# A change to a kernel

A Trainium2 kernel in raw Bass. Each change is traced through the code before it is run; then its result is given, and at the end why.

## The kernel

This version passes the check below. Parts that the changes do not touch are left out, as marked.

~~~python
from contextlib import ExitStack
import numpy as np
import concourse.bass as bass
from concourse import mybir
P = 128
D = 256
KH = D // P
WIDE = D + 16
PAIR = 2 * P
RING = 32
HALF = RING // 2
AHEAD = HALF // 2
TWO = 2
QUARTER = RING // 4
FOUR = 4
GROUP = 4
XBUFS = 8
BW = 2
SUPER = 18
COLS = 2 * SUPER
THIRDS = 3
SPAN = COLS // THIRDS
PARTS = 6
HEADS = 4
WIDTH = COLS // PARTS
# ... lines 26 to 34 stand in the diff
    pairs = -(-n_edges // PAIR)
    rounds = -(-pairs // RING)
    return pairs, rounds, rounds * RING, -(-(rounds + 1) * RING // P)
def list_sizes(n_nodes, n_edges):
    buckets = -(-n_nodes // (BW * P))
# ... lines 40 to 42 left out
def gnn(nc, x, src, dst, edge_weight, w1, b1, w2, b2, gamma, beta, eps_gin, w3, lists, stage_dram, z_dram, x1_dram, out):
    f32, i32, bf16 = mybir.dt.float32, mybir.dt.int32, mybir.dt.bfloat16
    ALU = mybir.AluOpType
    ACT = mybir.ActivationFunctionType
    AX = mybir.AxisListType
    ds = bass.ds
    N, E = x.shape[0], src.shape[0]
    NT = -(-N // P)
# ... lines 51 to 53 left out
    NBK, SPARE, ENTRIES = list_sizes(N, E)
    NB1 = NBK + 1
    NS = -(-NP // SUPER)
    FORE = NS // 2
    CHUNKS = E // P + 2 * NBK
    BLOCKS = -(-(-(-CHUNKS // (2 * RING)) * (2 * RING)) // P)
    BUCKET = BW * P
    assert NT == NBK * BW and NS * SUPER <= ROWS and NBK + COLS * P // SLOTS <= P and 2 * NS + 4 == NT and (-(-CHUNKS // (2 * RING)) + 1) * RING <= ROWS + RING
    assert RING == 32 and BATCH == 8 and NT % 2 == 0 and GROUP * XBUFS <= RING
    TURNS = 3 * 2 * -(-NB // 4)
    NG = -(-NT // GROUP)
    DUOS = NT // 2
# ... lines 66 to 71 stand in the diff
        def sb(name, shape, dt):
            return ctx.enter_context(nc.sbuf_tensor(name, shape, dt))
        def sem(name):
            return ctx.enter_context(nc.semaphore(name))
        x_pair = sb("x_pair", [P, 2, 2, D], f32)
        z_pair = sb("z_pair", [P, 2, KH, 2 * P], f32)
        ring_rows = sb("ring", [P, RING, 2, WIDE], f32)
        ring = ring_rows[:, :, :, 0:D]
        summands = ring_rows[:, :, :, 0:D + 1]
        ring_self = ring_rows[:, :, :, D]
        srcT = sb("srcT", [P, ROWS + RING, 2], i32)
# ... lines 83 to 98 left out
        bucket_i = sb("bucket_i", [P, COLS], i32)
        local_i = sb("local_i", [P, COLS], i32)
# ... lines 101 to 134 left out
        chunk_row_i = sb("chunk_row_i", [P, BLOCKS], i32)
# ... lines 136 to 138 left out
        first_pair = sb("first_pair", [P, NB1], f32)
        batches_i = sb("batches_i", [1, 3, NBK], i32)
        rounds_i = sb("rounds_i", [1, 2], i32)
        table2 = sb("table2", [1, NBK, 6], mybir.dt.uint16)
        work = sb("work", [P, WORK], f32)
        zero_row = sb("zero_row", [P, D], f32)
        all_ones = work[:, 3200:3200 + P]
        idx = sb("idx", [P, RING, 2], i32)
        ident = sb("ident", [P, P], f32)
# ... lines 148 to 184 left out
        x_group = ring_flat[:, XBUFS * GROUP * D:2 * XBUFS * GROUP * D].rearrange("p (g t d) -> p g t d", g=XBUFS, t=GROUP)
# ... lines 186 to 191 left out
        ps = ctx.enter_context(nc.psum_tensor("ps", [P, 8, 512], f32))
        acc = [ps[:, b, 0:D] for b in range(2)]
        acc_wide = [ps[:, b, 0:D + 1] for b in range(2)]
        p_aggT = ps[:, 2, :]
        p_hid = ps[:, 3, :]
        p_out = ps[:, 4, :]
        p_pack = ps[:, 5, 0:2 * SLOTS]
        p_rank = ps[:, 0, D + 1:D + 1 + (THIRDS + 1) * NB1].rearrange("p (q j) -> p q j", j=NB1)
        flat = ps[:, 6:8, :].rearrange("p b n -> p (b n)")
# ... lines 201 to 206 left out
        bucket_nodes = flat[:, 0:BUCKET]
        p_base = flat[:, rest:rest + THIRDS * NB1].rearrange("p (q j) -> p q j", j=NB1)
        rest += THIRDS * NB1
        p_packed = flat[:, rest:rest + 2 * COLS].rearrange("p (f c) -> p f c", f=2)
        assert rest + 2 * COLS <= 1024
        p_counts = ps[0:1, 5, 0:2 * NT]
        p_unsorted = ps[:, 6, 0:1]
# ... lines 214 to 217 left out
        of_run = work[:, at_of_run:at_values].rearrange("p (b c n) -> p b c n", b=PARTS, n=P)
        values = work[:, at_values:at_values + PARTS * WIDTH * P].rearrange("p (b c n f) -> p b c n f", b=PARTS, n=SLOTS, f=2)
        assert at_values + PARTS * WIDTH * P == WORK and NS * 2 * SLOTS <= WORK
        all_runs = work[:, 0:NS * 2 * SLOTS].rearrange("p (s n) -> p s n", s=NS)
# ... lines 222 to 227 stand in the diff
        w2T = wT[:, :, :].rearrange("p r c -> p (r c)")
        acc2 = [ps[:, b, :] for b in range(2)]
        p_sumT = ps[:, 2:4, :]
        p_conv = ps[:, 4:6, :]
        at_ones = 2 * BW * D
        ones2 = work[:, at_ones:at_ones + (ALONE + 1) * 2 * BUCKET].rearrange("p (b c n) -> p b c n", c=2, n=BUCKET)
# ... lines 234 to 236 left out
        assert at_ones + (ALONE + 1) * 2 * BUCKET <= 8704 and 8704 + KH * D <= WORK
        x1_bucket = ones_flat[:, 0:8 * BW * D].rearrange("p (i t d) -> p i t d", t=BW, d=D)
        diagonal = ones_flat[:, 8 * BW * D:8 * BW * D + 2 * BW * P].rearrange("p (b t n) -> p b t n", b=2, t=BW)
        summed2 = work[:, 0:BW * D].rearrange("p (t d) -> p t d", t=BW)
        sumT = work[:, BW * D:2 * BW * D].rearrange("p (t k n) -> p t k n", t=BW, k=KH)
        one_list = NB * PAIR
        as_list = lambda of, at: of[:, at:at + one_list].rearrange("p (b e) -> p b e", b=NB)
        src_i = as_list(ring_f, HALF * 2 * WIDE).bitcast(i32)
        src_f = as_list(ring_f, HALF * 2 * WIDE + one_list)
        dst_i = as_list(ones_flat, 0).bitcast(i32)
        next_i = as_list(ones_flat, one_list).bitcast(i32)
# ... lines 248 to 250 left out
        assert NS * 2 * SLOTS + 2 * one_list <= WORK
# ... lines 252 to 290 left out
        s_zn = sem("s_zn")
        s_zn_high = sem("s_zn_high")
        s_znT = sem("s_znT")
        s_xbuf = [sem(f"s_xbuf{i}") for i in range(XBUFS)]
        s_zbuf = [sem(f"s_zbuf{i}") for i in range(XBUFS)]
        s_xin = sem("s_xin")
        s_u = sem("s_u")
# ... lines 298 to 310 left out
        s_values = sem("s_values")
        s_quarter = sem("s_quarter")
        s_packed = sem("s_packed")
        s_kept = sem("s_kept")
# ... lines 315 to 330 stand in the diff
        s_onehot2 = sem("s_onehot2")
        s_added2 = sem("s_added2")
        s_bucket_nodes = sem("s_bucket_nodes")
        s_acc2 = sem("s_acc2")
# ... lines 335 to 347 left out
        s_passed = {e.engine: sem(f"s_passed_{n}") for n, e in (("dve", nc.vector), ("sp", nc.sync), ("pool", nc.gpsimd), ("act", nc.scalar), ("pe", nc.tensor))}
        block = ctx.enter_context(nc.Block())
        def entry(eng, j, columns):
            _, values = nc.values_load_multi_w_load_instructions(
                table[0:1, ds(j, 1), columns].rearrange("a t f -> a (t f)"), engines=[eng.engine], min_val=0, max_val=MOST,
                skip_runtime_bounds_check_because=IN_RANGE)
            return values
        def entry2(eng, j):
            _, values = nc.values_load_multi_w_load_instructions(
                table2[0:1, ds(j, 1), :].rearrange("a t f -> a (t f)"), engines=[eng.engine], min_val=0, max_val=ROWS,
                skip_runtime_bounds_check_because=IN_RANGE2)
            return values
        N_INDICES = -(-BLOCKS // 4)
        FIRST_SLOT = XBUFS - (NG - XBUFS) % XBUFS
        def slot_of(g):
            return (g + FIRST_SLOT) & (XBUFS - 1)
        def x_tile(g, t):
            return x_group[:, ds(slot_of(g), 1), t, :].rearrange("p a d -> p (a d)")
        def stand(eng):
            eng.sem_inc(s_passed[eng.engine], 1)
# ... lines 368 to 370 left out
        assert MOST < 1 << 16
        @block.sync
        def _(sp):
            def edges(to, of, count, at, s):
# ... lines 375 to 377 left out
                if full:
                    sp.dma_start(to[:, 0:full, :], of[at:at + full * P * PAIR].rearrange("(b p e) -> p b e", p=P, e=PAIR)).then_inc(s, 16)
                    n += 1
                if rows % P:
                    sp.dma_start(to[0:rows % P, full, :], of[at + full * P * PAIR:at + rows * PAIR].rearrange("(p e) -> p e", e=PAIR)).then_inc(s, 16)
                    n += 1
                if rest:
                    sp.dma_start(to[rows % P:rows % P + 1, rows // P, 0:rest], of[at + rows * PAIR:at + count].rearrange("(p e) -> p e", p=1)).then_inc(s, 16)
# ... lines 386 to 395 left out
            for h in range(2):
                begin = h * HALF if h else AHEAD
                sp.dma_start(idx[:, begin:(h + 1) * HALF, :], srcT[:, begin:(h + 1) * HALF, :]).then_inc(s_idx[h], 16)
            sp.dma_start(x_pair[:, 0, :, :], x[0:2 * P, :].rearrange("(t p) d -> p t d", p=P)).then_inc(s_x_pair, 16)
            sp.wait_ge(s_zero, 1)
# ... lines 401 to 406 stand in the diff
                with sp.Fori(0, n_sweeps) as sweep:
                    with sp.Fori(0, ROUNDS) as i:
                        r = sweep * ROUNDS + i
                        for g in range(4):
# ... lines 411 to 413 left out
                            sp.sem_inc(s_landed, QUARTER)
                            if g % 2 == 1:
                                h = g // 2
                                sp.dma_start(idx[:, h * HALF:(h + 1) * HALF, :],
                                             srcT[:, ds((i + 1) * RING + h * HALF, HALF), :]).then_inc(s_idx[h], 16)
                                sp.dma_start(self_next[:, h * HALF:(h + 1) * HALF, :],
                                             selfT[:, ds((i + 1) * RING + h * HALF, HALF), :]).then_inc(s_idx[h], 16)
# ... lines 421 to 424 left out
            sp.sem_inc(s_followed, 1)
            def load_group(g):
                at, size = slot_of(g), GROUP if g < NG - 1 else LG
                rows = min(N - g * GROUP * P, size * P) // size
                sp.wait_ge(s_zkept, 16 * -(-(g * GROUP + size) // 2))
                sp.dma_start(z_group[:, at, 0:size // 2, :, :].rearrange("p m f n -> p (m f n)"),
                             z_dram[g, :, 0:size // 2, :].rearrange("p m n -> p (m n)")).then_inc(s_zbuf[g % XBUFS], 16)
                sp.dma_start(x_group[0:rows, at, 0:size, :].rearrange("p t d -> p (t d)"),
                             x[g * GROUP * P:g * GROUP * P + rows * size, :].rearrange("(p t) d -> p (t d)", t=size)).then_inc(s_xbuf[g % XBUFS], 16)
                return 16
            want, total = {}, [0] * XBUFS
            def ask(g):
                total[g % XBUFS] += load_group(g)
                want[g] = total[g % XBUFS]
            def ready(g):
                if g < NG:
                    sp.wait_ge(s_zbuf[g % XBUFS], 16 * (g // XBUFS + 1))
                    sp.wait_ge(s_xbuf[g % XBUFS], want[g])
                    sp.sem_inc(s_xin, 1)
            sp.wait_ge(s_acc, NT)
            for g in range(min(XBUFS, NG)):
                ask(g)
            for g in range(5):
                ready(g)
# ... lines 449 to 474 stand in the diff
            nc.gpsimd.memset(src_i[:, NB - 1, :], 0).then_inc(s_fill, 1)
            nc.gpsimd.memset(dst_i[:, NB - 1, :], BIG).then_inc(s_fill, 1)
            nc.gpsimd.memset(next_i[:, NB - 1, :], BIG).then_inc(s_fill, 1)
            nc.gpsimd.memset(w_f[:, NB - 1, :], 0.0).then_inc(s_fill, 1)
            nc.gpsimd.memset(srcT[:, ROWS:ROWS + RING, :], 0).then_inc(s_fill, 1)
            nc.gpsimd.iota(part_i[:, :], pattern=[[0, 1]], base=0, channel_multiplier=1).then_inc(s_iota, 1)
            nc.gpsimd.iota(iota_i, pattern=[[1, BUCKET]], base=0, channel_multiplier=0).then_inc(s_iota, 1)
            nc.gpsimd.iota(limit_i, pattern=[[P, NT + 1]], base=0, channel_multiplier=0).then_inc(s_iota, 1)
            nc.gpsimd.iota(chunk_at_i[:, :], pattern=[[P, BLOCKS]], base=0, channel_multiplier=1).then_inc(s_iota, 1)
            nc.gpsimd.iota(col_i[:, :, :], pattern=[[1, SPAN], [-1, SPAN]], base=0, channel_multiplier=0).then_inc(s_iota, 1)
            nc.gpsimd.iota(sweep_i[:, :], pattern=[[PADP, NT + 1]], base=0, channel_multiplier=0).then_inc(s_iota, 1)
            def gather(q, c):
                nc.gpsimd.indirect_dma_start(
                    out=ring[:, q, c, :], out_offset=None, in_=x,
                    in_offset=bass.IndirectOffsetOnAxis(ap=idx[:, q, c:c + 1], axis=0)).then_inc(s_gathered[q // QUARTER], 16)
            def selves_of(q, of):
                nc.gpsimd.tensor_copy(ring_self[:, q:q + QUARTER, :], of[:, q:q + QUARTER, :]).then_inc(s_selfed, 1)
            pool.wait_ge(s_first, 16)
            for h in range(2):
                for q in range(h * HALF, (h + 1) * HALF):
                    if q in (AHEAD, HALF):
# ... lines 496 to 498 left out
                    if q == HALF - 1:
# ... lines 500 to 502 left out
                    elif q > HALF and (q + 1) % QUARTER == 0:
# ... lines 504 to 506 left out
            with pool.Fori(1, n_sweeps * ROUNDS) as r:
                for h in range(2):
                    pool.wait_ge(s_idx[h], r * 32 + 16)
                    stand(pool)
                    for q in range(h * HALF, (h + 1) * HALF):
                        if q % FOUR == 0:
                            pool.wait_ge(s_entered, r * RING + (q - RING + FOUR + 1))
# ... lines 514 to 520 left out
            def put_run(n, h):
                nc.gpsimd.indirect_dma_start(
                    out=lists, out_offset=bass.IndirectOffsetOnAxis(ap=target[:, n:n + 1], axis=0),
                    in_=all_runs[:, n, :], in_offset=None).then_inc(s_run[h], 16)
# ... lines 525 to 533 left out
                put_run(FORE + i, 1)
            pool.wait_ge(s_run[0], 16 * FORE)
            pool.wait_ge(s_run[1], 16 * (NS - FORE))
            pool.wait_ge(s_chunks, 1)
            for b in range(BLOCKS):
# ... lines 539 to 564 stand in the diff
            def setup(ins):
                done[0] += 1
                ins.then_inc(s_setup, 1)
            def sync():
                dve.wait_ge(s_setup, done[0])
# ... lines 570 to 572 left out
            nc.vector.memset(zero_row[:, :], 0.0).then_inc(s_zero, 1)
# ... lines 574 to 582 left out
            setup(nc.vector.tensor_scalar(ident[:, :], iota_f[:, 0:P], part_f[:, 0:1], None, ALU.is_equal))
            setup(nc.vector.tensor_scalar(after_bf[:, :], iota_f[:, 0:P], part_f[:, 0:1], None, ALU.is_gt))
            setup(nc.vector.tensor_scalar(run_offset[:, :], part_f[:, :], float(SLOTS), None, ALU.mult))
# ... lines 586 to 667 left out
            nc.vector.tensor_scalar(self_term[:, :], ident[:, :], eps1_col[:, 0:1], None, ALU.mult).then_inc(s_const, 1)
# ... lines 669 to 672 left out
            def members(k):
# ... lines 674 to 677 left out
                nc.vector.tensor_scalar(bucket_i[:, :], src_k, 8, None, ALU.arith_shift_right).then_inc(s_sort, 1)
                nc.vector.tensor_scalar(local_i[:, :], src_k, BUCKET - 1, None, ALU.bitwise_and).then_inc(s_sort, 1)
                nc.vector.tensor_scalar(pad[:, :], dst_k, float(BIG), None, ALU.is_ge).then_inc(s_sort, 1)
# ... lines 681 to 692 left out
                nc.vector.tensor_tensor(member, p_bucket.unsqueeze(2).to_broadcast([P, COLS, NBK]),
                                        iota_f[:, 0:NBK].unsqueeze(1).to_broadcast([P, COLS, NBK]), ALU.is_equal).then_inc(s_sort, 1)
# ... lines 695 to 711 left out
            def places(k, fore):
# ... lines 713 to 716 left out
                def reduced(q):
                    nc.vector.tensor_reduce(place_f[:, q * SPAN:(q + 1) * SPAN], p_sel, AX.X, ALU.add).then_inc(s_sort, 1)
                nc.vector.tensor_reduce(within[:, :].rearrange("p (q a) -> p q a", q=THIRDS), p_same, AX.X, ALU.add).then_inc(s_sort, 1)
                dve.wait_ge(s_ranks_f, k + 1)
                total = ranks_f[:, THIRDS, :]
                nc.vector.tensor_scalar(runs_i[:, :], total, float(SLOTS - 1), None, ALU.add).then_inc(s_sort, 1)
                after(k, n0 + 2)
                nc.vector.tensor_scalar(runs_i[:, :], runs_i[:, :], 6, None, ALU.arith_shift_right).then_inc(s_sort, 1)
# ... lines 725 to 732 left out
                else:
                    nc.vector.tensor_scalar(first_slot[:, :], run_at[:, :], float(SLOTS), None, ALU.mult).then_inc(s_sort, 1)
# ... lines 735 to 737 left out
                nc.vector.tensor_tensor(shifted[:, 1:NB1 + 1], filled[:, :], first_slot[:, :], ALU.subtract).then_inc(s_sort, 1)
                after(k, n0 + 8)
                of_third(0)
                nc.vector.tensor_tensor(jump[:, :], shifted[:, 1:NB1 + 1], shifted[:, 0:NB1], ALU.subtract).then_inc(s_sort, 1)
# ... lines 742 to 763 left out
                nc.vector.tensor_scalar(parts_i[:, 0, :], place_i[:, :], 6, None, ALU.arith_shift_right).then_inc(s_sort, 1)
# ... lines 765 to 775 left out
            def keyed(k, parts, tile=None):
                found = None
                for q in parts:
# ... lines 779 to 781 left out
                    nc.vector.tensor_tensor(slot_is[:, q % 2, :, :], p_iota[:, 0:SLOTS].unsqueeze(1).to_broadcast([P, WIDTH, SLOTS]),
                                            current[:, 1, mine].unsqueeze(2).to_broadcast([P, WIDTH, SLOTS]), ALU.is_equal).then_inc(s_slot_is, 1)
# ... lines 784 to 833 left out
            nc.vector.tensor_copy(selfT[:, PADP:PADP + RING, :], selfT[:, 0:RING, :]).then_inc(s_selves, 1)
# ... lines 835 to 839 left out
            def bucket_regions():
                after(NS, 0)
                setup(nc.vector.tensor_scalar(region_i[:, :], filled[:, :], float(2 * SLOTS + PAIR - 1), None, ALU.add))
                setup(nc.vector.tensor_scalar(pairs_i[:, :], filled[:, :], float(PAIR - 1), None, ALU.add))
                sync()
                setup(nc.vector.tensor_scalar(region_i[:, :], region_i[:, :], 8, None, ALU.arith_shift_right))
                setup(nc.vector.tensor_scalar(pairs_i[:, :], pairs_i[:, :], 8, None, ALU.arith_shift_right))
# ... lines 847 to 851 left out
                setup(nc.vector.tensor_tensor(first_pair[:, :], pairs_to[:, :], pairs_i[:, :], ALU.subtract))
                sync()
                setup(nc.vector.tensor_scalar(begin_row[:, :], begin_row[:, :], 2.0, 2.0, ALU.mult, ALU.add))
                setup(nc.vector.tensor_scalar(first_chunk[:, :], first_pair[:, :], 2.0, None, ALU.mult))
                sync()
            def run_targets():
                setup(nc.vector.tensor_scalar(shifted[:, 1:NBK + 1], begin_row[:, 0:NBK], float(P), None, ALU.mult))
                setup(nc.vector.memset(shifted[:, NB1:NB1 + 1], 0.0))
                sync()
                setup(nc.vector.tensor_tensor(jump[:, :], shifted[:, 1:NB1 + 1], shifted[:, 0:NB1], ALU.subtract))
                sync()
                for n0 in range(0, NS, FLAT_ROWS):
                    for n in range(n0, min(n0 + FLAT_ROWS, NS)):
                        setup(nc.vector.scalar_tensor_tensor(out=many_at[:, n - n0, :], in0=iota_f[:, 0:NB1], scalar=run_bucket[:, n:n + 1],
                                                             in1=jump[:, :], op0=ALU.is_lt, op1=ALU.mult,
                                                             accum_out=run_begin[:, n:n + 1]))
                    sync()
                nc.vector.scalar_tensor_tensor(out=target[:, :], in0=target_f[:, :], scalar=run_offset[:, 0:1], in1=run_begin[:, :],
# ... lines 870 to 876 stand in the diff
                setup(nc.vector.tensor_copy(table2[0:1, :, END2], pairs_to[0:1, 0:NBK]))
                sync()
                setup(nc.vector.tensor_tensor(jump[:, :], shifted[:, 1:NB1 + 1], shifted[:, 0:NB1], ALU.subtract))
                setup(nc.vector.tensor_scalar(rounds_i[:, 0:1], rounds_i[:, 0:1], 5, None, ALU.arith_shift_right))
                setup(nc.vector.tensor_scalar(chosen[0:1, 0:NBK], batches_i[:, 0, :], 2.0, float(BATCH), ALU.mult, ALU.min))
                setup(nc.vector.scalar_tensor_tensor(out=pairs_to[0:1, 0:NBK], in0=batches_i[:, 0, :], scalar=2.0, in1=first_pair[0:1, 0:NBK],
# ... lines 883 to 886 left out
                setup(nc.vector.tensor_tensor(first_pair[0:1, 0:NBK], pairs_to[0:1, 0:NBK], chosen[0:1, 0:NBK], ALU.subtract))
                sync()
                setup(nc.vector.tensor_scalar(batches_i[:, 2, :], batches_i[:, 1, :], TWO, None, ALU.bitwise_and))
                setup(nc.vector.tensor_copy(table2[0:1, :, HEAD2], first_pair[0:1, 0:NBK]))
                setup(nc.vector.memset(table2[0:1, 0:1, PREV2], 0))
                setup(nc.vector.tensor_copy(table2[0:1, 1:NBK, PREV2], first_pair[0:1, 0:NBK - 1]))
                sync()
                setup(nc.vector.tensor_tensor(taken[0:1, 0:NBK], first_pair[0:1, 0:NBK], batches_i[:, 2, :], ALU.subtract))
                sync()
                setup(nc.vector.tensor_copy(table2[0:1, :, M42], taken[0:1, 0:NBK]))
                for b0 in range(0, BLOCKS, FLAT_ROWS):
                    for b in range(b0, min(b0 + FLAT_ROWS, BLOCKS)):
# ... lines 899 to 901 left out
                setup(nc.vector.tensor_tensor(chunk_row_i[:, :], chunk_row[:, :], chunk_at[:, :], ALU.add))
# ... lines 903 to 960 left out
            def affine_high(g, size, half):
                dve.wait_ge(s_xin, g + 1)
                if half is not None:
                    dve.wait_ge(s_znT, (g - 1) * GROUP)
                    stand(dve)
                nc.vector.tensor_scalar(zn[:, half or 0, 1, 0:size * P].rearrange("p (m n) -> p m n", m=size // 2),
                                        z_group[:, ds(slot_of(g), 1), 0:size // 2, 1, :].rearrange("p a m n -> p (a m) n"),
                                        scale[:, 1:2], shift[:, 1:2], ALU.mult, ALU.add).then_inc(s_zn_high, 1)
            def add_group(g, size, half):
                for t in range(size):
                    dve.wait_ge(s_znT, g * GROUP + t + 1)
                    stand(dve)
                    mine = x_tile(g, t)
                    nc.vector.scalar_tensor_tensor(
                        out=mine, in0=mine, scalar=2.0, in1=ps[:, half * GROUP + t, 0:D], op0=ALU.mult, op1=ALU.add).then_inc(s_u, 1)
            def stats_group(g, size):
                for t in range(size):
                    dve.wait_ge(s_u, g * GROUP + t + 1)
# ... lines 979 to 991 left out
            def norm_group(g, half, size, coming):
                add_group(g, size, half)
                factors_group(g - 1, GROUP)
                dve.wait_ge(s_un, g)
                stand(dve)
# ... lines 997 to 1002 stand in the diff
            nc.vector.tensor_scalar(zn[:, 1, 1, :].rearrange("p (m n) -> p m n", m=GROUP // 2), z_group[:, slot_of(1), :, 1, :],
                                    scale[:, 1:2], shift[:, 1:2], ALU.mult, ALU.add).then_inc(s_zn_high, 1)
            add_group(0, GROUP, 0)
# ... lines 1006 to 1014 stand in the diff
            factors_group(NG - 1, LG)
            dve.wait_ge(s_followed, 1)
            for n in range(N_INDICES):
                size = min(4, BLOCKS - 4 * n) * P
                mine = slice(4 * n * P, 4 * n * P + size)
                dve.wait_ge(s_rows2T, n + 1)
                setup(nc.vector.tensor_copy(key_i[:, 0:size], ps[:, 2 + n % 2, 0:size]))
                sync()
                setup(nc.vector.tensor_scalar(idx2[:, mine], key_i[:, 0:size], 8, None, ALU.arith_shift_right))
                sync()
                nc.vector.scalar_tensor_tensor(out=into2[:, mine], in0=idx2[:, mine], scalar=-float(BUCKET),
                                               in1=ps[:, 2 + n % 2, 0:size], op0=ALU.mult, op1=ALU.add).then_inc(s_keys2, 1)
            def steps2(j):
                new, m4, head, m2, end, prev_head = entry2(dve, j)
                def weighted(to, p, n):
                    at = nc.s_assert_within(p, 0, ROWS - n, skip_runtime_bounds_check_because=IN_RANGE2)
# ... lines 1031 to 1035 left out
                with dve.If(new < m4):
                    dve.wait_ge(s_added2, prev_head + RING)
# ... lines 1038 to 1040 left out
                with dve.If(new + 2 * TWO < m4):
                    with dve.Fori(new + 2 * TWO, m4, 2 * TWO) as p:
                        for b in range(0, 2 * TWO, TWO):
                            dve.wait_ge(s_added2, p + (b + RING - TWO))
                            weighted(loop2[:, b:b + TWO], p + b, TWO)
                with dve.If(m4 < head):
                    dve.wait_ge(s_added2, m4 + (RING - TWO))
                    stand(dve)
                    weighted(loop2[:, 0:TWO], m4, TWO)
                dve.wait_ge(s_added2, new + RING)
# ... lines 1051 to 1056 left out
            def finish(i):
# ... lines 1058 to 1061 left out
                nc.vector.scalar_tensor_tensor(out=mine, in0=p_conv[:, :, 0:D], scalar=0.0, in1=mine, op0=ALU.max, op1=ALU.add).then_inc(s_res, 1)
# ... lines 1063 to 1083 left out
            dve.wait_ge(s_list2, N_INDICES)
            dve.wait_ge(s_keys2, N_INDICES)
# ... lines 1086 to 1101 left out
        def _(pe):
# ... lines 1103 to 1130 left out
            def own(k, t, to):
                pe.wait_ge(s_x_pair, k * 16 + (32 if isinstance(k, int) and k == DUOS - 1 else 16))
                nc.tensor.matmul(to, self_term[:, :], x_pair[:, ds(k & 1, 1), t, :].rearrange("p a d -> p (a d)"),
                                 start=False, stop=True).then_inc(s_acc, 1)
            def sum_tile(j, bank, others):
# ... lines 1136 to 1142 left out
                nc.tensor.matmul(wide, zeros[0:1, 0:P], zeros[0:1, 0:D + 1], start=True, stop=False).then_inc(s_added, TILE_ONES)
# ... lines 1144 to 1267 left out
            pe.sem_inc(s_quarter, PARTS)
            pe.sem_inc(s_added2, RING)
            for k in range(5):
                two_tiles(k, k)
            with pe.Fori(5, NS) as k:
# ... lines 1273 to 1282 left out
            def turn_group(g, size, half, first):
                pe.wait_ge(s_zn, g + 1)
                pe.wait_ge(s_zn_high, g + 1)
                if not first:
                    pe.wait_ge(s_u, (g - 1) * GROUP)
                for t in range(size):
                    for m in range(KH):
                        last = nc.tensor.transpose(ps[:, half * GROUP + t, m * P:(m + 1) * P],
                                                   zn[:, half, m, 0:size * P].rearrange("p (n t) -> p t n", t=size)[:, t, :], ident[:, :])
# ... lines 1292 to 1303 stand in the diff
                        if 2 <= n < N_INDICES + 2:
                            pe.wait_ge(s_keys2, n - 1)
                        elif n >= N_INDICES + 2:
                            pe.wait_ge(s_list2, n - 1 - N_INDICES)
                        for b in range(4 * m, min(4 * m + 4, BLOCKS)):
                            last = nc.tensor.transpose(ps[:, 2 + n % 2, (b - 4 * m) * P:(b - 4 * m + 1) * P],
                                                       rows2[:, b, :, column], ident[:, :])
                        last.then_inc(s_rows2T, 1)
            turn_lists()
            pe.wait_ge(s_u, NT)
            pe.wait_ge(s_chunks, 1)
            pe.wait_ge(s_w3, 16)
            def sum_bucket(j, bank, others):
                new, m4, head, m2, end, _ = entry2(pe, j)
                to = acc2[bank]
                nc.tensor.matmul(to, zeros[0:1, 0:P], zeros[0:1, :], start=True, stop=True)
                def add(p, ones_of, n):
                    pe.wait_ge(s_landed2, p + n)
                    pe.wait_ge(s_onehot2, p + n)
                    for b in range(n):
                        for c in range(2):
                            for t in range(BW):
                                last = nc.tensor.matmul(to[:, t * D:(t + 1) * D], ones_of[:, b, c, t * P:(t + 1) * P],
                                                        ring[:, ds((p + b) & (RING - 1), 1), c, :].rearrange("p a d -> p (a d)"),
                                                        start=False, stop=True, skip_group_check=True)
                    last.then_inc(s_added2, n)
                with pe.If(new < m4):
                    with pe.Fori(new, m4, 2 * TWO) as p:
# ... lines 1332 to 1389 left out
        def _(act):
# ... lines 1391 to 1396 left out
            act.dma_start(eps_col[:, :], eps_gin.rearrange("(a b) -> a b", a=1).to_broadcast([P, 1])).then_inc(s_weights, 16)
            for to, of in ((w1s, w1), (w2s, w2)):
                act.dma_start(to[:, :, :], of.rearrange("(k p) n -> p k n", p=P)).then_inc(s_weights, 16)
# ... lines 1400 to 1404 left out
            for to in (srcT, dstT, wT):
                for c in range(2):
                    for b0 in range(0, NB, 4):
                        n = min(4, NB - b0)
                        act.wait_ge(s_turned, n_bank + 1)
                        nc.scalar.activation(to[:, b0 * P:(b0 + n) * P, c], ps[:, banks[n_bank % 4], 0:n * P], ACT.Copy).then_inc(s_lists, 1)
                        n_bank += 1
                if to is srcT:
                    act.wait_ge(s_lists, n_bank)
                    for c in range(2):
                        nc.scalar.activation(to[:, PADP:PADP + RING, c], to[:, 0:RING, c], ACT.Copy).then_inc(s_wrap, 1)
# ... lines 1416 to 1496 left out
            with act.Fori(5, NS) as k:
# ... lines 1498 to 1520 left out
                act.wait_ge(s_un, g + 1)
                for t in range(size):
                    mine = x_tile(g, t)
                    nc.scalar.activation(mine, mine, ACT.Identity, bias=lshift[:, t:t + 1], scale=lrstd[:, t:t + 1]).then_inc(s_x1, 1)
# ... lines 1525 to 1532 stand in the diff
                    act.wait_ge(s_znT, (g - 1) * GROUP)
                    stand(act)
                nc.scalar.activation(zn[:, half, 0, 0:size * P].rearrange("p (m n) -> p m n", m=size // 2),
                                     z_group[:, ds(slot_of(g), 1), 0:size // 2, 0, :].rearrange("p a m n -> p (a m) n"),
                                     ACT.Identity, bias=shift[:, 0:1], scale=scale[:, 0:1]).then_inc(s_zn, 1)
            act.wait_ge(s_affine, 1)
            def norm_group(g, half, size, coming):
                if coming:
                    affine_low(g + 2, coming, half, False)
                apply(g - 1, GROUP)
                keep_x1(g - 1, GROUP, 1 - half)
                deviations_u(g, size)
            affine_low(0, GROUP, 0, True)
            affine_low(1, GROUP, 1, True)
# ... lines 1547 to 1555 stand in the diff
            apply(NG - 1, LG)
            keep_x1(NG - 1, LG, 0)
            for m in range(N_INDICES):
                n = N_INDICES + m
                size = min(4, BLOCKS - 4 * m) * P
                act.wait_ge(s_rows2T, n + 1)
                nc.scalar.activation(w2T[:, 4 * m * P:4 * m * P + size], ps[:, 2 + n % 2, 0:size], ACT.Copy).then_inc(s_list2, 1)
            act.wait_ge(s_list2, N_INDICES)
# ... lines 1564 to 1566 left out
            def turned2(i):
                act.wait_ge(s_sum2_turned, i + 1)
                nc.scalar.activation(sumT.rearrange("p t k n -> p t (k n)"), p_sumT[:, :, 0:D], ACT.Copy).then_inc(s_sum2T, 1)
# ... lines 1570 to 1578 left out
            def store(i):
                act.wait_ge(s_y, (i + 1) * BW)
                stand(act)
                if not (isinstance(i, int) and i == 0):
                    act.wait_ge(s_out, i * 16)
                    stand(act)
                if isinstance(i, int) and i == NBK - 1:
# ... lines 1586 to 1590 left out
            def load_x1(i):
                if not (isinstance(i, int) and i == 0):
                    act.wait_ge(s_x1_in, i * 16)
                    stand(act)
                act.dma_start(x1_bucket[:, ds(i & 7, 1), :, :].rearrange("p a t d -> p (a t) d"),
                              x1_dram[ds(i * (BW * P), BW * P), :].rearrange("(t p) d -> p t d", p=P)).then_inc(s_x1_in, 16)
            def diagonals(j, bank):
                for t in range(BW):
                    last = nc.scalar.activation(diagonal[:, bank, t, :], ident[:, :], ACT.Copy, scale=self_weight[:, ds(j * BW + t, 1)])
                last.then_inc(s_diagonal, 1)
            def bucket(j, bank, n):
                if n >= 5:
                    norm(j - 5)
                    store(j - 5)
                load_x1(j)
                diagonals(j, bank)
                if n >= 4:
                    deviations_v(j - 4)
# ... lines 1609 to 1616 stand in the diff
                bucket(2 * h, 0, 6)
                bucket(2 * h + 1, 1, 6)
            if NBK % 2:
                bucket(NBK - 1, 0, 6)
            deviations_v(NBK - 4)
# ... lines 1622 to 1628 left out
def kernel(x, src, dst, edge_attr_16, edge_weight, L0_gnn_W1, L0_gnn_b1, L0_gnn_W2, L0_gnn_b2,
# ... lines 1630 to 1643 left out
    out = nc.dram_tensor("out", (n, D), mybir.dt.float32, kind="ExternalOutput").ap()
    entries = list_sizes(n, arrays["in_src"].shape[0])[2]
    groups = -(-edge_sizes(arrays["in_src"].shape[0])[0] // SUPER)
    lists = nc.dram_tensor("lists", (entries, 2), mybir.dt.float32, kind="Internal").ap()
    stage_dram = nc.dram_tensor("stage_dram", (groups, P, 2 * SLOTS), mybir.dt.float32, kind="Internal").ap()
    x1_dram = nc.dram_tensor("x1_dram", (-(-n // P) * P, D), mybir.dt.float32, kind="Internal").ap()
# ... lines 1650 to 1652 left out
~~~

## The check

Each version is built for the chip and then run in the instruction-level simulator with its race detector on. The run must end, and the outputs must be finite and agree with the reference within bounds. A version can fail by a data race, a semaphore race, a deadlock, NaN or inf, wrong values, a read of memory that it has not written, or a refusal by the build. The simulator fills memory that was never written with NaN and refuses most reads of bytes that still belong to an earlier tile.

## Change 1, to the kernel above

~~~diff
--- before.py
+++ after.py
@@ -26,9 +26,12 @@
 BATCH = 8
 TILE_ONES = BATCH + TWO
 ALONE = 2 * TWO + BATCH
+EARLY = 18
+STEPS = HALF // TWO
 SLOTS = 64
 BIG = 1 << 20
 IN_RANGE = "the table's entries are clamped to the pairs of a sweep when they are computed"
+IN_RANGE3 = "a group's number is that of a node's, and the nodes fill the groups"
 IN_RANGE2 = "the buckets' chunks are counted from the edges, and all edges fill no more than these pairs"
 NORM_EPS = 1e-5
 def edge_sizes(n_edges):
@@ -66,6 +69,7 @@
     WORK = COLS * NBK // 2 + COLS * NBK // 4 + 2 * PARTS * WIDTH * P
     ZEROS = ENTRIES // (P * P)
     LG = NT - (NG - 1) * GROUP
+    assert BUCKET * GROUP * P == 1 << 17 and EARLY % 2 == 0 and EARLY < NG - 3
     assert NG % 2 == 1 and NG > XBUFS and LG == 2 and (N - (NG - 1) * GROUP * P) % LG == 0
     ctx = ExitStack()
     with ctx:
@@ -222,6 +226,12 @@
         rows2 = work[:, 0:BLOCKS * 2 * P].rearrange("p (b n f) -> p b n f", n=P, f=2)
         ring_f = ring_rows[:, :, :, :].rearrange("p a c d -> p (a c d)")
         assert BLOCKS * 2 * P <= NS * 2 * SLOTS and NS * 2 * SLOTS + 4 * P <= 8704 and RING * 2 <= 4 * P and LG <= 2
+        EARLY_CHUNKS = 2 * RING
+        p_keys = ps[:, 0, D:D + P]
+        p_most = ps[0:1, 0, D + P:D + 2 * P]
+        most = sb("most", [P, 1], f32)
+        most_i = sb("most_i", [1, STEPS], i32)
+        normed_by = sb("normed_by", [1, STEPS], mybir.dt.uint16)
         key_i = work[:, NS * 2 * SLOTS:NS * 2 * SLOTS + 4 * P].bitcast(i32)
         idx2 = srcT[:, :, :].rearrange("p r c -> p (r c)")
         into2 = dstT[:, :, :].rearrange("p r c -> p (r c)")
@@ -315,16 +325,22 @@
         s_staged = sem("s_staged")
         s_zero = sem("s_zero")
         s_zero_rows = sem("s_zero_rows")
+        s_x1_zero = sem("s_x1_zero")
         s_followed = sem("s_followed")
         s_back = [sem(f"s_back{h}") for h in range(2)]
         s_targets = sem("s_targets")
         s_chunks = sem("s_chunks")
         s_run = [sem(f"s_run{h}") for h in range(2)]
         s_rows2 = sem("s_rows2")
+        s_rows2_first = sem("s_rows2_first")
+        s_most = sem("s_most")
+        s_early = sem("s_early")
+        s_normed = sem("s_normed")
         s_keys2 = sem("s_keys2")
         s_rows2T = sem("s_rows2T")
         s_list2 = sem("s_list2")
         s_x1_kept = [sem(f"s_x1_kept{h}") for h in range(2)]
+        s_x1_late = [sem(f"s_x1_late{g}") for g in range(XBUFS)]
         s_idx2 = [sem(f"s_idx2_{h}") for h in range(2)]
         s_row2 = [sem(f"s_row2_{g}") for g in range(RING // TWO)]
         s_landed2 = sem("s_landed2")
@@ -401,6 +417,10 @@
             for b in range(ZEROS):
                 sp.dma_start(lists[b * P * P:(b + 1) * P * P, :].rearrange("(p n) f -> p (n f)", p=P),
                              zero_row[:, :]).then_inc(s_zero_rows, 16)
+            for t in range(0, NT, GROUP):
+                n = min(GROUP, NT - t)
+                sp.dma_start(x1_dram[t * P:(t + n) * P, :].rearrange("(t p) d -> p t d", p=P),
+                             zero_row[:, :].unsqueeze(1).to_broadcast([P, n, D])).then_inc(s_x1_zero, 16)
             sp.wait_ge(s_table, 1)
             n_sweeps = sp.value_load(sweeps[0:1, 0:1], min_val=1, max_val=NT)
             def follow(n_sweeps):
@@ -449,26 +469,34 @@
             for g in range(NG):
                 if g + XBUFS < NG:
                     sp.wait_ge(s_x1_kept[g % 2], 16 * (g // 2 + 1))
+                    sp.sem_inc(s_normed, 1)
                     ask(g + XBUFS)
-                ready(g + 5)
-            rounds2 = sp.value_load(rounds_i[0:1, 0:1], min_val=1, max_val=-(-CHUNKS // (2 * RING)))
+                    ready(g + 5)
+                else:
+                    ready(g + 5)
+                    sp.wait_ge(s_x1_late[g - (NG - XBUFS)], 16)
+                    sp.sem_inc(s_normed, 1)
+            rounds2 = sp.value_load(rounds_i[0:1, 0:1], min_val=2, max_val=-(-CHUNKS // (2 * RING)))
             pairs2 = sp.value_load(rounds_i[0:1, 1:2], min_val=0, max_val=CHUNKS // 2)
             def load_idx2(row, h):
                 sp.dma_start(idx[:, h * HALF:(h + 1) * HALF, :], srcT[:, ds(row + h * HALF, HALF), :]).then_inc(s_idx2[h], 16)
-            sp.wait_ge(s_keys2, 1)
-            for h in range(2):
-                load_idx2(0, h)
-            sp.wait_ge(s_keys2, N_INDICES)
-            with sp.Fori(0, rounds2) as r:
+            def landed2(r, g):
+                with sp.If(r * RING + g * TWO < pairs2):
+                    sp.wait_ge(s_row2[g], r * (32 * TWO) + 32 * TWO)
+                    sp.sem_inc(s_landed2, TWO)
+            for g in range(RING // TWO):
+                landed2(0, g)
+                if (g + 1) * TWO % HALF == 0:
+                    sp.wait_ge(s_keys2, N_INDICES)
+                    load_idx2(RING, g * TWO // HALF)
+            with sp.Fori(1, rounds2) as r:
                 for g in range(RING // TWO):
-                    with sp.If(r * RING + g * TWO < pairs2):
-                        sp.wait_ge(s_row2[g], r * (32 * TWO) + 32 * TWO)
-                        sp.sem_inc(s_landed2, TWO)
+                    landed2(r, g)
                     if (g + 1) * TWO % HALF == 0:
-                        sp.wait_ge(s_idx2[g * TWO // HALF], r * 16 + 16)
+                        sp.wait_ge(s_idx2[g * TWO // HALF], r * 16)
                         load_idx2((r + 1) * RING, g * TWO // HALF)
             for h in range(2):
-                sp.wait_ge(s_idx2[h], rounds2 * 16 + 16)
+                sp.wait_ge(s_idx2[h], rounds2 * 16)
             stand(sp)
         @block.gpsimd
         def _(pool):
@@ -539,26 +567,45 @@
                 nc.gpsimd.indirect_dma_start(
                     out=rows2[:, b, :, :].rearrange("p n f -> p (n f)"), out_offset=None,
                     in_=lists.rearrange("(c n) f -> c (n f)", n=P),
-                    in_offset=bass.IndirectOffsetOnAxis(ap=chunk_row_i[:, b:b + 1], axis=0)).then_inc(s_rows2, 16)
-            rounds2 = pool.value_load(rounds_i[0:1, 0:1], min_val=1, max_val=-(-CHUNKS // (2 * RING)))
+                    in_offset=bass.IndirectOffsetOnAxis(ap=chunk_row_i[:, b:b + 1], axis=0)).then_inc(s_rows2 if b else s_rows2_first, 16)
+            rounds2 = pool.value_load(rounds_i[0:1, 0:1], min_val=2, max_val=-(-CHUNKS // (2 * RING)))
             pairs2 = pool.value_load(rounds_i[0:1, 1:2], min_val=0, max_val=CHUNKS // 2)
-            for h in range(2):
-                pool.wait_ge(s_x1_kept[h], 16 * ((NG + 1 - h) // 2))
             def gather2(q, c):
                 nc.gpsimd.indirect_dma_start(
                     out=ring[:, q, c, :], out_offset=None, in_=x1_dram,
                     in_offset=bass.IndirectOffsetOnAxis(ap=idx[:, q, c:c + 1], axis=0)).then_inc(s_row2[q // TWO], 16)
-            with pool.Fori(0, rounds2) as r:
+            def gather_step(q):
+                for b in range(TWO):
+                    for c in range(2):
+                        gather2(q + b, c)
+            pool.wait_ge(s_early, 2)
+            _, normed = nc.values_load_multi_w_load_instructions(
+                normed_by[0:1, :], engines=[pool.engine], min_val=1, max_val=NG, skip_runtime_bounds_check_because=IN_RANGE3)
+            for step in range(STEPS):
+                q = step * TWO
+                slot = (2 * WIDE * (q + TWO) - 1) // (GROUP * D)
+                begun = NG - XBUFS + min(slot + 1, XBUFS)
+                pool.wait_ge(s_zn, begun)
+                pool.wait_ge(s_zn_high, begun)
+                if slot >= XBUFS:
+                    pool.wait_ge(s_normed, NG - XBUFS + slot - XBUFS + 1)
+                with pool.If(q < pairs2):
+                    pool.wait_ge(s_normed, normed[step])
+                    stand(pool)
+                    gather_step(q)
+            pool.wait_ge(s_normed, NG)
+            for q in range(HALF, RING, TWO):
+                with pool.If(q < pairs2):
+                    gather_step(q)
+            with pool.Fori(1, rounds2) as r:
                 for h in range(2):
-                    pool.wait_ge(s_idx2[h], r * 16 + 16)
+                    pool.wait_ge(s_idx2[h], r * 16)
                     stand(pool)
                     for q in range(h * HALF, (h + 1) * HALF, TWO):
                         with pool.If(r * RING + q < pairs2):
                             pool.wait_ge(s_added2, r * RING + q + 2)
                             stand(pool)
-                            for b in range(TWO):
-                                for c in range(2):
-                                    gather2(q + b, c)
+                            gather_step(q)
         @block.vector
         def _(dve):
             done = [0]
@@ -870,7 +917,7 @@
                                                op0=ALU.add, op1=ALU.add).then_inc(s_targets, 1)
             def chunk_rows():
                 setup(nc.vector.tensor_tensor(shifted[:, 1:NB1 + 1], begin_row[:, :], first_chunk[:, :], ALU.subtract))
-                setup(nc.vector.tensor_scalar(rounds_i[:, 0:1], first_pair[0:1, NBK:NB1], float(RING - 1), float(RING), ALU.add, ALU.max))
+                setup(nc.vector.tensor_scalar(rounds_i[:, 0:1], first_pair[0:1, NBK:NB1], float(RING - 1), float(2 * RING), ALU.add, ALU.max))
                 setup(nc.vector.tensor_copy(rounds_i[:, 1:2], first_pair[0:1, NBK:NB1]))
                 setup(nc.vector.tensor_scalar(batches_i[:, 0, :], pairs_i[0:1, 0:NBK], 1, None, ALU.arith_shift_right))
                 setup(nc.vector.tensor_copy(table2[0:1, :, NEW2], first_pair[0:1, 0:NBK]))
@@ -997,6 +1044,17 @@
                 stats_group(g, size)
                 if coming:
                     affine_high(g + 2, coming, half)
+            def early_indices():
+                dve.wait_ge(s_znT, EARLY * GROUP + 1)
+                dve.wait_ge(s_followed, 1)
+                setup(nc.vector.tensor_copy(key_i[:, 0:EARLY_CHUNKS], p_keys[:, 0:EARLY_CHUNKS]))
+                setup(nc.vector.tensor_reduce(most_i[:, :], p_most[:, 0:2 * HALF].rearrange("p (s c) -> p s c", s=STEPS), AX.X, ALU.max))
+                sync()
+                nc.vector.tensor_scalar(idx[:, :, :].rearrange("p q c -> p (q c)"), key_i[:, 0:EARLY_CHUNKS], 8, None,
+                                        ALU.arith_shift_right).then_inc(s_early, 1)
+                setup(nc.vector.tensor_scalar(most_i[:, :], most_i[:, :], 17, None, ALU.arith_shift_right))
+                sync()
+                nc.vector.tensor_scalar(normed_by[:, :], most_i[:, :], 1.0, None, ALU.add).then_inc(s_early, 1)
             dve.wait_ge(s_affine, 1)
             affine_high(0, GROUP, None)
             dve.wait_ge(s_xin, 2)
@@ -1006,9 +1064,16 @@
             stats_group(0, GROUP)
             affine_high(2, GROUP, 0)
             norm_group(1, 1, GROUP, GROUP)
-            with dve.Fori(1, NG // 2 - 1) as h:
+            with dve.Fori(1, EARLY // 2 - 1) as h:
                 norm_group(2 * h, 0, GROUP, GROUP)
                 norm_group(2 * h + 1, 1, GROUP, GROUP)
+            norm_group(EARLY - 2, 0, GROUP, GROUP)
+            dve.wait_ge(s_rows2_first, 16)
+            nc.vector.tensor_reduce(most[:, :], rows2[:, 0, :, 0], AX.X, ALU.max).then_inc(s_most, 1)
+            norm_group(EARLY - 1, 1, GROUP, GROUP)
+            early_indices()
+            for g in range(EARLY, NG - 3):
+                norm_group(g, g % 2, GROUP, GROUP)
             norm_group(NG - 3, 0, GROUP, LG)
             norm_group(NG - 2, 1, GROUP, 0)
             norm_group(NG - 1, 0, LG, 0)
@@ -1292,12 +1357,19 @@
                     last.then_inc(s_znT, 1)
             turn_group(0, GROUP, 0, True)
             turn_group(1, GROUP, 1, True)
-            with pe.Fori(1, NG // 2) as h:
+            with pe.Fori(1, EARLY // 2) as h:
                 turn_group(2 * h, GROUP, 0, False)
                 turn_group(2 * h + 1, GROUP, 1, False)
+            pe.wait_ge(s_u, (EARLY - 1) * GROUP)
+            pe.wait_ge(s_most, 1)
+            pe.wait_ge(s_rows2_first, 16)
+            nc.tensor.transpose(p_keys, rows2[:, 0, :, 0], ident[:, :])
+            nc.tensor.transpose(p_most, most[:, 0:1], ident[:, :])
+            for g in range(EARLY, NG - 1):
+                turn_group(g, GROUP, g % 2, False)
             turn_group(NG - 1, LG, 0, False)
             def turn_lists():
-                pe.wait_ge(s_rows2, 16 * BLOCKS)
+                pe.wait_ge(s_rows2, 16 * (BLOCKS - 1))
                 for column in range(2):
                     for m in range(N_INDICES):
                         n = column * N_INDICES + m
@@ -1525,8 +1597,11 @@
             def keep_x1(g, size, half):
                 act.wait_ge(s_x1, g * GROUP + size)
                 stand(act)
+                if isinstance(g, int) and g == 0:
+                    act.wait_ge(s_x1_zero, 16 * NG)
                 act.dma_start(x1_dram[ds(g * (GROUP * P), size * P), :].rearrange("(p t) d -> p (t d)", p=P),
-                              x_group[:, ds(slot_of(g), 1), 0:size, :].rearrange("p a t d -> p (a t d)")).then_inc(s_x1_kept[half], 16)
+                              x_group[:, ds(slot_of(g), 1), 0:size, :].rearrange("p a t d -> p (a t d)")).then_inc(
+                                  s_x1_late[g - (NG - XBUFS)] if isinstance(g, int) and g >= NG - XBUFS else s_x1_kept[half], 16)
             def affine_low(g, size, half, first):
                 act.wait_ge(s_xin, g + 1)
                 if not first:
@@ -1547,9 +1622,11 @@
             affine_low(2, GROUP, 0, False)
             deviations_u(0, GROUP)
             norm_group(1, 1, GROUP, GROUP)
-            with act.Fori(1, NG // 2 - 1) as h:
+            with act.Fori(1, (NG - XBUFS + 1) // 2) as h:
                 norm_group(2 * h, 0, GROUP, GROUP)
                 norm_group(2 * h + 1, 1, GROUP, GROUP)
+            for g in range(NG - XBUFS + 1, NG - 3):
+                norm_group(g, g % 2, GROUP, GROUP)
             norm_group(NG - 3, 0, GROUP, LG)
             norm_group(NG - 2, 1, GROUP, 0)
             norm_group(NG - 1, 0, LG, 0)
@@ -1609,8 +1686,7 @@
                 if n >= 1:
                     turned2(j - 1)
                 sums_out(j, bank)
-            for h in range(2):
-                act.wait_ge(s_x1_kept[h], 16 * ((NG + 1 - h) // 2))
+            act.wait_ge(s_normed, NG)
             for j in range(6):
                 bucket(j, j % 2, j)
             with act.Fori(3, NBK // 2) as h:
~~~

### Trace

1. Hunks in order.
- Constants: `EARLY = 18`, `STEPS = 8`, a bounds string and an assert.
- Views `p_keys` and `p_most` in bank 0, columns 256–383 and 384–511; new SBUF `most`, `most_i`, `normed_by`.
- Semaphores: `s_x1_zero`, `s_rows2_first`, `s_most`, `s_early`, `s_normed`, eight `s_x1_late`.
- SP: zero-fills `x1_dram`, publishes `s_normed`, and peels round 0 of the index loads.
- Pool: gathers the first 16 ring entries early, then the rest, then rounds from 1.
- DVE: `rounds_i` is at least 2; `early_indices`; the group loop is split.
- PE: two extra transposes between groups 17 and 18.
- ACT: waits for the zeros; late groups get their own semaphore; the loop is split.

2. Sizes. `NG % 2 == 1`, `LG == 2` and `2 * NS + 4 == NT` fit NG = 25, NT = 98, NBK = 49, NS = 47 as one consistent set; the real N is not shown. `EARLY < NG - 3` then reads 18 < 22.

3. Bank 0: can the new transposes overwrite or collide with a reader? Before them PE has `pe.wait_ge(s_u, (EARLY - 1) * GROUP)`, 68. `add_group(16)` brings `s_u` to 68, so DVE's reads of half 0 for group 16 are over. Group 17 used banks 4–7. `turn_group(18)` then writes bank 0 columns 0–255 at t = 0, leaving columns 256–511. DVE's `dve.wait_ge(s_znT, EARLY * GROUP + 1)`, 73, is met by that tile, and the Trainium skill's TensorE page says matmuls complete in program order, so both transposes are finished by then. PE goes on in banks 1–3, then 4–7 for group 19. Bank 0 is next written for group 20, behind `s_u` ≥ 76, which needs `add_group(18)`, placed after `early_indices` and its `sync()`. Nothing printed touches bank 0 between.

4. Does that order lock? PE waits on `s_most`, which DVE sends after `norm_group(16)`. That needs `s_znT` ≥ 68, from groups PE turned earlier. `norm_group(17)` needs group 17, also already turned. `early_indices` needs group 18, whose `affine_high(18)` ran inside `norm_group(16)`. `s_rows2_first` comes from Pool's block 0 gather, behind list work for which DVE's part stands earlier in its code. No cycle among these.

5. Contents of `idx`. `p_keys[n, chunk]` for chunks 0–63 is copied to `key_i`, shifted by 8 and written flat, 32 × 2 = 64 entries. This is the first 64 columns of what `idx2` later computes by the same shift. `key_i` starts past `rows2`, so block gathers in flight do not meet it. Old sweep users of `idx` are behind `dve.wait_ge(s_followed, 1)`. Some other tenants of that strip of `work` are in omitted lines.

6. `most`. Row-wise max over 128 keys gives [128,1]; its transpose is [1,128], matching `p_most`. The first 32 chunks reduce as s = 8, c = 4: four chunks per two-pair step, which matches `gather_step`. A key is node × 256 + local, so a shift by 17 is node // 512, the group, as the assert states. Adding 1 gives the number of groups that must be stored. Pool waits `s_early` ≥ 2, sent by two DVE instructions, before loading the values. The operands are one PSUM input each and int32 or uint16 outputs in SBUF, which are legal.

7. Ring against `z_group` and `x_group`. One ring entry is 544 floats; a slot is 1024. For q = 0 the end is 1088, slot 1, so `begun` = 17 + 2 = 19: groups 17 and 18 in slots 0 and 1 have been read by both affines. For q = 12, 7616 falls in slot 7 and `begun` = 25, all. For q = 14, 8704 falls in slot 8, x slot 0, and needs `s_normed` ≥ 18, so group 17 is stored. `FIRST_SLOT` = 8 − 17 % 8 = 7, so group 17 has slot (17 + 7) & 7 = 0, as the formula wants. Entries from 16 up wait for `s_normed` ≥ 25. The z placement at the front of the ring is in an omitted line, but the formula is consistent with x starting at 8192.

8. Is `s_normed` = k the same as groups 0 to k−1 stored? SP increments it for g < 17 after `s_x1_kept[g % 2]` reaches 16 × (g // 2 + 1), and for g ≥ 17 after `s_x1_late[g - 17]`. ACT's dynamic loop runs h = 1..8, groups 2..17, keeping 1..16 on `s_x1_kept`; the static calls keep 17..24 on the eight late semaphores, one DMA each. Two keeps of one parity could share a count, since the Trainium skill's DMA page warns that one semaphore with two DMAs in flight can fill early. Group 2's keep in `norm_group(3)` needs affine 5, hence `s_xin` 6. `ready(5)` comes only after SP has seen group 0 kept, so the parity pair is apart. For later g the same chain holds: keep g+2 sits behind affine g+5, which waits for `ready(g+5)`, after keep g.

9. SP's tail. At g = 17 it does `ready(22)`, then waits for group 17's store. That store is in `norm_group(18)`, needing affine 20 and so `s_xin` 21; 23 have been given. At g = 18, `ready(23)`, then the store in `norm_group(19)`. The margin persists to the end, so there is no deadlock.

10. `x1_dram` zeros: 25 DMAs, all 400 counts awaited by ACT before group 0's keep, so zeros cannot land over results. Early gathers read rows at or below the group whose store has been counted, while later groups' stores touch other rows. Could a detector count the whole table as read? The gather's offsets name specific rows; the Trainium skill does not say how a detector draws them. On actual bytes there is no overlap, and the zeros leave no unwritten table.

11. Round 0 of the indices. `landed2(0, g)` for g = 0..7 precedes `load_idx2(RING, 0)`, so gathers out of that half are complete; those with q ≥ `pairs2` never ran. The reload also waits for all of `s_keys2`. Pool at round r waits `s_idx2` ≥ 16r; the peel gives 16 before r = 1. The final wait, rounds2 × 16, equals 1 + (rounds2 − 1) loads. `rounds_i` clamped at 64 >> 5 = 2 fits `min_val=2`. The dropped `s_added2` wait in round 0 guarded nothing, since `pe.sem_inc(s_added2, RING)` pre-fills it.

12. Other splits: DVE h = 1..8 gives 2..15, then 16, 17, 18..21, 22–24; PE 2..17, 18..23, 24. `s_rows2` falls to BLOCKS − 1, and block 0 was awaited earlier on PE. SBUF growth is under 100 bytes; thirteen semaphores are added to a total not fully shown.

13. No printed line yields a failure. The riskiest access is the early gather into ring bytes still used by groups and out of a half-filled `x1_dram`; it is closed by `pool.wait_ge(s_zn, begun)`, its `s_zn_high` twin, for q = 14 the wait for `s_normed` ≥ 18, and `pool.wait_ge(s_normed, normed[step])`. The residual risk is a race report on the table or a hidden tenant of `work`. A pass is expected.

Verdict before the run: it passes the check (chance of passing: 70 in 100).

### Result

The version passed the check. It also gave the right result on a Trainium2 chip.

## Why change 1 passed

A near version failed with a semaphore race:

~~~text
SemaphoreRace: Activation (I-19078) increments semaphore 200:s_x1_kept1 from 144 to 160 and is not ordered after SP (I-361)'s wait for it >= 144, which can be met by Activation (I-19078) (incremented it to 144) and also by this update: on hardware the wait may pass after either.
~~~

From that version to this one (the hunks that bear on the fault; 2 others are left out):

~~~diff
--- before.py
+++ after.py
@@ -340,4 +341,5 @@
         s_list2 = sem("s_list2")
         s_x1_kept = [sem(f"s_x1_kept{h}") for h in range(2)]
+        s_x1_late = [sem(f"s_x1_late{g}") for g in range(XBUFS)]
         s_idx2 = [sem(f"s_idx2_{h}") for h in range(2)]
         s_row2 = [sem(f"s_row2_{g}") for g in range(RING // TWO)]
@@ -469,5 +475,5 @@
                 else:
                     ready(g + 5)
-                    sp.wait_ge(s_x1_kept[g % 2], 16 * (g // 2 + 1))
+                    sp.wait_ge(s_x1_late[g - (NG - XBUFS)], 16)
                     sp.sem_inc(s_normed, 1)
             rounds2 = sp.value_load(rounds_i[0:1, 0:1], min_val=2, max_val=-(-CHUNKS // (2 * RING)))
@@ -1592,6 +1598,9 @@
                 act.wait_ge(s_x1, g * GROUP + size)
                 stand(act)
+                if isinstance(g, int) and g == 0:
+                    act.wait_ge(s_x1_zero, 16 * NG)
                 act.dma_start(x1_dram[ds(g * (GROUP * P), size * P), :].rearrange("(p t) d -> p (t d)", p=P),
-                              x_group[:, ds(slot_of(g), 1), 0:size, :].rearrange("p a t d -> p (a t d)")).then_inc(s_x1_kept[half], 16)
+                              x_group[:, ds(slot_of(g), 1), 0:size, :].rearrange("p a t d -> p (a t d)")).then_inc(
+                                  s_x1_late[g - (NG - XBUFS)] if isinstance(g, int) and g >= NG - XBUFS else s_x1_kept[half], 16)
             def affine_low(g, size, half, first):
                 act.wait_ge(s_xin, g + 1)
@@ -1614,7 +1623,9 @@
             deviations_u(0, GROUP)
             norm_group(1, 1, GROUP, GROUP)
-            with act.Fori(1, NG // 2 - 1) as h:
+            with act.Fori(1, (NG - XBUFS + 1) // 2) as h:
                 norm_group(2 * h, 0, GROUP, GROUP)
                 norm_group(2 * h + 1, 1, GROUP, GROUP)
+            for g in range(NG - XBUFS + 1, NG - 3):
+                norm_group(g, g % 2, GROUP, GROUP)
             norm_group(NG - 3, 0, GROUP, LG)
             norm_group(NG - 2, 1, GROUP, 0)
@@ -1676,6 +1687,5 @@
                     turned2(j - 1)
                 sums_out(j, bank)
-            for h in range(2):
-                act.wait_ge(s_x1_kept[h], 16 * ((NG + 1 - h) // 2))
+            act.wait_ge(s_normed, NG)
             for j in range(6):
                 bucket(j, j % 2, j)
~~~

The easiest break is SP's wait for one group's store on a counter that a later store of the same parity also raises. For g below 17 SP does `sp.wait_ge(s_x1_kept[g % 2], 16 * (g // 2 + 1))` before `ready(g + 5)`. Group g+2's keep comes after `affine_low(g + 5)`, which needs that `s_xin`, so it cannot start before the wait has passed.

From g = 17 the order turns: `ready(g + 5)` comes first. In the near version SP then waited for `s_x1_kept[1]` ≥ 144, nine stores, with the ninth being group 17. `ready(22)` had already released ACT to `norm_group(20)`, which keeps group 19 and raises 144 to 160. That is the pair of values in the message; that the pair is groups 17 and 19 is derived from the counts.

The rule behind the message is that a later increment that could also meet a wait must be ordered after that wait or after the increments that the wait counts; group 19's store was ordered after neither. The Trainium skill's DMA page gives the reason, since a second DMA's engine completions can fill the first one's count.

Here groups 17 to 24 each have their own `s_x1_late`, raised by one DMA, and SP waits on `s_x1_late[g - (NG - XBUFS)]`. The ACT loop stops at group 17, so keeps 17 to 24 are static and can pick that semaphore.

The trace in hindsight. The forecast was right. Step 8 decided it: it tested whether two keeps of one parity can share a count, and showed groups 0 to 16 ordered through `ready(g + 5)` and 17 to 24 on eight single-DMA semaphores. It did not say that the reversed order from g = 17 leaves group 19's store unordered after SP's wait for group 17's, though step 9 has the 23 releases that show it.

Step 12 is false at "DVE h = 1..8 gives 2..15": `Fori(1, EARLY // 2 - 1)` is `Fori(1, 8)`, so h runs 1 to 7; the groups 2..15 are right. Step 6's "one PSUM input each" holds only for the copy into `key_i` and the reduce into `most_i`; the shifts and the add that follow read SBUF, and its conclusion stands.

The pass settles the doubts about a race report on the table and a hidden tenant of `work` for the check; the chip result was also right. The 144 agrees with NG = 25. Step 7 leaned on an omitted `z_group` line.

To carry over. When a wait is added for one DMA of a series on a shared semaphore, check that the next DMA on it cannot be issued before that wait has passed or before the increments it counts have arrived; if neither order holds, give each DMA its own semaphore.
